# A change to a kernel

A Trainium2 kernel in raw Bass. Each change is traced through the code before it is run; then its result is given, and at the end why.

## The inputs

The reference program's inputs, by name, type and shape:

~~~text
x: float32 [8, 512, 512]
ctx_1024: float32 [8, 512, 512]
g_xattn: float32 [1]
g_ffn: float32 [1]
L0_xattn_Wq: float32 [1024, 512]
L0_xattn_bq: float32 [1024]
L0_xattn_Wk: float32 [1024, 512]
L0_xattn_bk: float32 [1024]
L0_xattn_Wv: float32 [1024, 512]
L0_xattn_bv: float32 [1024]
L0_xattn_Wo: float32 [512, 1024]
L0_ffn_w1: float32 [2048, 512]
L0_ffn_conv_w: float32 [2048, 1, 3]
L0_ffn_conv_b: float32 [2048]
L0_ffn_w2: float32 [512, 2048]
~~~

## The kernel

This version passes the check below. Parts that the changes do not touch are left out, as marked.

~~~python
from contextlib import ExitStack
import concourse.bass as bass
from concourse import mybir
P = 128
ALU = mybir.AluOpType
ACT = mybir.ActivationFunctionType
F32 = mybir.dt.float32
F32R = mybir.dt.float32r
BF16 = mybir.dt.bfloat16
AX_X = mybir.AxisListType.X
NB, S, D = 8, 512, 512
H, DK = 16, 64
HD = H * DK
F = 2048
DC = D // P
# ... lines 16 to 21 stand in the diff
UNITS = 2 * H
TASKS = []
for _p in range(NP):
    TASKS.append((4 * _p, 1, "K", (_p + 1) % NP, (_p + 1) // NP))
    TASKS.append((4 * _p + 2, 1, "Q", (_p + 1) % NP, (_p + 1) // NP))
    TASKS.append((4 * _p + 3, 1, "V", (_p + 2) % NP, (_p + 2) // NP))
TASKS += [(27, 0, "X", 0, 1), (28, 0, "X", 1, 1), (29, 0, "X", 2, 1), (29, 1, "X", 3, 1)]
TASKS.sort(key=lambda t: t[:2])
# ... lines 30 to 37 stand in the diff
    if isinstance(value, int) and value <= 0:
        return
    eng.wait_ge(sem, value)
def wait_apart(eng, sem, value):
    eng.wait_ge(sem, value)
    eng.nop(nofuse=True)
def over_batches(eng, body):
    body(Batch(0, first=True))
    with eng.Fori(1, NB - 1) as b:
        body(Batch(b))
    body(Batch(NB - 1, last=True))
def attention_pass(nc, x, ctx_t, wq_t, wk_t, wv_t, bq, bk, bv, ident_dram, context_dram):
    with ExitStack() as stack:
        def sb(name, shape, dt):
            return stack.enter_context(nc.sbuf_tensor(name, shape, dt))
        def sem(name):
            return stack.enter_context(nc.semaphore(name))
        scores = stack.enter_context(nc.psum_tensor("scores", [P, 2, 2, S], F32))
        turned = stack.enter_context(nc.psum_tensor("turned", [P, 2, TC, P], F32))
        proj = stack.enter_context(nc.psum_tensor("proj", [P, S], F32))
# ... lines 58 to 73 left out
        ident = sb("ident_sb", [P, P], F32)
# ... lines 75 to 79 left out
        consts_in = sem("consts_in")
        half_set, bias_scaled = sem("half_set"), sem("bias_scaled")
        stage_in = [sem("stage_in0"), sem("stage_in1")]
        weight_high, weight_low = sem("weight_high"), sem("weight_low")
        x_in = sem("x_in")
        ct_in = [sem("ct_in0"), sem("ct_in1")]
        ct_high, ct_low = sem("ct_high"), sem("ct_low")
        stats_done, var_done, rstd_done, xn_done = sem("stats_done"), sem("var_done"), sem("rstd_done"), sem("xn_done")
        mean_done = sem("mean_done")
        task_done, task_high, task_low = sem("task_done"), sem("task_high"), sem("task_low")
        k_copied = [sem("k_copied0"), sem("k_copied1")]
        scores_done, max_done, exp_done = sem("scores_done"), sem("max_done"), sem("exp_done")
        inv_done, probs_done = sem("inv_done"), sem("probs_done")
        turned_done, pt_high, pt_low = sem("turned_done"), sem("pt_high"), sem("pt_low")
        pv_done, low_rows_done, context_done = sem("pv_done"), sem("low_rows_done"), sem("context_done")
        stored = [sem("stored0"), sem("stored1")]
# ... lines 96 to 120 left out
        def free_v(eng, bt, which, ahead):
            if bt is not None:
                wait(eng, pv_done, bt.upto(H, ahead * H + 4 * (which // 2) - 4))
        def free_pair(eng, bt, which, ahead):
            if bt is not None:
                wait(eng, scores_done, bt.upto(UNITS, ahead * UNITS + 4 * (which - 1)))
        block = stack.enter_context(nc.Block())
        @block.sync
        def _(sp):
            sp.dma_start(x_sb[:], x[0].rearrange("(t p) d -> p t d", p=P)).then_inc(x_in, 16)
            sp.dma_start(ident[:], ident_dram).then_inc(consts_in, 16)
            sp.dma_start(bq_sb[:], bq).then_inc(consts_in, 16)
            sp.dma_start(bk_sb[:], bk).then_inc(consts_in, 16)
            sp.dma_start(bv_sb[:], bv).then_inc(consts_in, 16)
            for i, (w, c) in enumerate(order):
                wait(sp, weight_low, i - 1)
                stage = probs[:, i % 2].rearrange("p a s -> p (a s)")
                sp.dma_start(stage, w_dram[w][c * P:(c + 1) * P, :]).then_inc(stage_in[i % 2], 16)
                if i < 2:
                    sp.dma_start(ct_raw[:, i], ctx_t[0, i * P:(i + 1) * P, :]).then_inc(ct_in[i], 16)
            for c in (2, 3):
                wait(sp, ct_low, c - 1)
# ... lines 143 to 149 left out
            def body(bt):
                for u in range(UNITS):
                    if not bt.last:
                        if u == 2:
                            sp.wait_ge(task_done, done_tasks(bt, "X", TC - 1))
                            sp.dma_start(x_sb[:], x[bt.b + 1].rearrange("(t p) d -> p t d", p=P)).then_inc(x_in, 16)
                        if u in (4, 5):
                            sp.wait_ge(ct_low, bt.upto(DC, u - 1))
                            sp.dma_start(ct_raw[:, u % 2], ctx_t[bt.b + 1, (u - 4) * P:(u - 3) * P, :]).then_inc(ct_in[u % 2], 16)
                        if u == 25:
                            for c in (2, 3):
                                sp.wait_ge(ct_low, bt.upto(DC, DC + c - 1))
                                sp.dma_start(ct_raw[:, c % 2], ctx_t[bt.b + 1, c * P:(c + 1) * P, :]).then_inc(ct_in[c % 2], 16)
                    for n, kind, which, ahead in tasks_of(bt, u, 0) + tasks_of(bt, u, 1):
                        if kind == "K":
                            copy_k(bt, task_count(bt, n), which, ahead)
                    if u % 4 == 1 and not (bt.first and u == 1):
                        store(bt, u // 4 - 1)
                if bt.last:
                    store(bt, NP - 1)
# ... lines 170 to 177 left out
        def _(pool):
# ... lines 179 to 183 left out
            def context_low(base, c):
                pool.wait_ge(ct_high, base + c + 1)
                pool.tensor_tensor(ctL[:, c], ct_raw[:, c % 2], ctH[:, c].bitcast(F32), ALU.subtract).then_inc(ct_low, 1)
# ... lines 187 to 195 left out
            def body(bt):
                for u in range(UNITS):
                    normalise(bt, u)
                    if not bt.last:
                        if u == 14:
                            inverse_deviation(bt.b + 1)
                        if u in (24, 25):
                            for c in (2 * (u - 24), 2 * (u - 24) + 1):
                                context_low(bt.b * DC + DC, c)
            over_batches(pool, body)
        @block.scalar
        def _(act):
            def copy_scaled(out, in_, scale):
                return act.activation(out, in_, ACT.Copy, scale=scale)
            def context_high(base, c, count):
                act.wait_ge(ct_in[c % 2], base * 8 + 16 * (c // 2 + 1))
                if count is not None:
                    act.wait_ge(task_done, count)
                act.copy(ctH[:, c], ct_raw[:, c % 2]).then_inc(ct_high, 1)
# ... lines 215 to 240 left out
            def exponentials(bt, u):
# ... lines 242 to 244 left out
                for q in range(2):
                    act.activation(probs[:, u % 2, q], scores[:, u % 2, q], ACT.Exp, bias=neg_max[:, u % 2, q:q + 1],
                                   accum_out=row_sum[:, u % 2, q:q + 1]).then_inc(exp_done, 1)
# ... lines 248 to 257 left out
            def body(bt):
                for u in range(UNITS):
                    if u % 2 == 1 and not (bt.first and u == 1):
                        upper_rows(bt, u // 2 - 1)
                    if not (bt.first and u == 0):
                        turned_high(bt, u - 1)
                    for n, kind, which, ahead in tasks_of(bt, u, 0):
                        high_part(bt, task_count(bt, n), kind, which, ahead)
                    for n, kind, which, ahead in tasks_of(bt, u, 1):
                        high_part(bt, task_count(bt, n), kind, which, ahead)
                    if not (bt.last and u == UNITS - 1):
                        exponentials(bt, u + 1)
                    if u in (24, 25) and not bt.last:
                        last_reader = next(n for n, t in enumerate(TASKS) if t[2:] == ("K", NP - 1, 0))
                        for c in (2 * (u - 24), 2 * (u - 24) + 1):
                            context_high(bt.b * DC + DC, c, task_count(bt, last_reader))
                if bt.last:
                    turned_high(bt, UNITS - 1)
                    upper_rows(bt, H - 1)
            over_batches(act, body)
        @block.vector
        def _(dve):
            def layer_norm_stats(n):
                dve.wait_ge(x_in, n * 16 + 16)
                for t in range(TC):
                    ins = dve.bn_stats(stats[:, t], x_sb[:, t])
                ins.then_inc(stats_done, 1)
                wait_apart(dve, stats_done, n + 1)
                for t in range(TC):
                    ins = dve.bn_aggr(mean_var[:, t], stats[:, t])
# ... lines 288 to 295 left out
            def low_part(bt, count, kind, which, ahead):
# ... lines 297 to 301 left out
                elif kind == "V":
                    for t in range(2):
                        src = proj[:, t * 4 * DK:(t + 1) * 4 * DK].rearrange("p (h d) -> p h d", h=4)
                        ins = dve.tensor_tensor(v_part(which, 1)[:, t], src, v_part(which, 0)[:, t].bitcast(F32), ALU.subtract)
                    ins.then_inc(task_low, 1)
                else:
# ... lines 308 to 311 left out
                    for head, rows in ((0, lo), (1, hi)):
                        ins = dve.scalar_tensor_tensor(dst[head], proj[rows], bias[rows, p], src[rows, a, head].bitcast(F32),
# ... lines 314 to 336 left out
            def add_context(bt, h):
                dve.wait_ge(low_rows_done, bt.upto(H, h + 1))
                if h % 2 == 0:
                    wait(dve, stored[h // 2 % 2], bt.upto(16 * NP // 2, 16 * (h // 4)))
                rows = slice(64 * (h % 2), 64 * (h % 2) + 64)
                dve.scalar_tensor_tensor(context[rows, h // 2 % 2], out_acc[0:64], bv_sb[:, h % H:h % H + 1], low_rows[:],
                                         ALU.add, ALU.add).then_inc(context_done, 1)
            row_max(Batch(0), 0)
            def body(bt):
# ... lines 346 to 368 left out
        def _(pe):
# ... lines 370 to 372 left out
            def project(bt, count, kind, which, ahead):
                wait(pe, task_high, count - 1)
                wait(pe, task_low, count - 1)
# ... lines 376 to 379 left out
                elif kind == "V":
                    if ahead or bt is None:
                        pe.wait_ge(ct_low, DC if bt is None else bt.upto(DC, 2 * DC))
# ... lines 383 to 399 left out
            pe.wait_ge(consts_in, 64)
# ... lines 401 to 404 left out
            def score(bt, u):
                h = u // 2
                head, a = h % 2, h // 2 % 2
                wait(pe, exp_done, bt.upto(2 * UNITS, 2 * u - 2))
                if u % 4 == 0:
                    pe.wait_ge(task_low, task_upto(bt, "Q", h // 2))
                    pe.wait_ge(k_copied[a], bt.upto(32 * NP // 2, 32 * (h // 4 + 1)))
# ... lines 412 to 421 left out
            def turn(bt, u):
                pe.wait_ge(probs_done, bt.upto(2 * UNITS, 2 * u + 2))
                wait(pe, pt_high, bt.upto(UNITS, u))
                wait(pe, pt_low, bt.upto(UNITS, u))
# ... lines 426 to 429 left out
            def weigh(bt, h):
# ... lines 431 to 434 left out
                wait(pe, context_done, bt.upto(H, h))
# ... lines 436 to 441 left out
            def body(bt):
                for u in range(UNITS):
                    if u % 2 == 1 and not (bt.first and u == 1):
                        weigh(bt, u // 2 - 1)
                    if scores_first(u):
                        score(bt, u + 1)
                    if not (bt.first and u == 0):
                        turn(bt, u - 1)
                    for n, kind, which, ahead in tasks_of(bt, u, 0):
                        project(bt, task_count(bt, n), kind, which, ahead)
                    if not scores_first(u) and not (bt.last and u == UNITS - 1):
                        score(bt, u + 1)
                    for n, kind, which, ahead in tasks_of(bt, u, 1):
                        project(bt, task_count(bt, n), kind, which, ahead)
                if bt.last:
                    turn(bt, UNITS - 1)
                    weigh(bt, H - 1)
            over_batches(pe, body)
def mlp_pass(nc, x, context_dram, wo_t, w1_t, w2_t, conv_w, conv_b, g_xattn, g_ffn, ident_dram, ident16_dram, out):
    with ExitStack() as stack:
        def sb(name, shape, dt):
            return stack.enter_context(nc.sbuf_tensor(name, shape, dt))
        def sem(name):
            return stack.enter_context(nc.semaphore(name))
        down_acc = stack.enter_context(nc.psum_tensor("down_acc", [P, TC, D], F32))
        wo_acc = stack.enter_context(nc.psum_tensor("wo_acc", [P, D], F32))
        up_acc = stack.enter_context(nc.psum_tensor("up_acc", [P, 2, S], F32))
        misc = stack.enter_context(nc.psum_tensor("misc", [P, S], F32))
        woH, woL = sb("woH", [P, NP, D], F32R), sb("woL", [P, NP, D], F32R)
        w1q, w2q = sb("w1q", [P, DC, F], BF16), sb("w2q", [P, FC, D], BF16)
        c_raw = sb("c_raw", [P, 2, S], F32)
        cH, cL = sb("cH", [P, NP, S], F32R), sb("cL", [P, NP, S], F32R)
        x1 = sb("x1", [P, 2, TC, D], F32)
        xn = sb("xn", [P, 2, D], F32)
# ... lines 476 to 482 stand in the diff
        act_q = sb("act_q", [P, FC, S], BF16)
        act_max = sb("act_max", [P, 2, S], F32)
# ... lines 485 to 497 stand in the diff
        c_in = [sem(f"c_in{i}") for i in range(2)]
        c_high, c_low = sem("c_high"), sem("c_low")
        x_in = [sem("x_in_m0"), sem("x_in_m1")]
        wo_done, x1_done, var_done, rstd_done = sem("wo_done"), sem("x1_done"), sem("var_done_m"), sem("rstd_done_m")
        xq_done, xqT_turned, xqT_done = sem("xq_done"), sem("xqT_turned"), sem("xqT_done")
        up_diag, up_spread, up_scale_done = sem("up_diag"), sem("up_spread"), sem("up_scale_done")
        up_done, hidden_done, products_done, left_added, conv_done, act_done = (
            sem("up_done"), sem("hidden_done"), sem("products_done"), sem("left_added"), sem("conv_done"), sem("act_done"))
        act_max_done, max_turned, max_read = sem("act_max_done"), sem("max_turned"), sem("max_read")
        down_diag, down_spread, down_quant_done = sem("down_diag"), sem("down_spread"), sem("down_quant_done")
        scaled_even, scaled_odd, act_q_done = sem("scaled_even"), sem("scaled_odd"), sem("act_q_done")
# ... lines 509 to 556 stand in the diff
                    sp.dma_start(rows[t], x1[:, par, t]).then_inc(stored[par], 16)
            def store_count(bt, par, of):
                return bt.upto(8 * TC, 8 * TC if par == 1 else 0)
            over_batches2(sp, body)
            for a in range(2):
                sp.wait_ge(stored[a], 16 * TC * NB // 2)
        @block.gpsimd
        def _(pool):
            pool.memset(minus_half[:], -0.5).then_inc(half_set, 1)
            pool.memset(ones[:], 1.0).then_inc(ones_set, 1)
            pool.memset(hidden[:], 0.0).then_inc(zeros_set, 1)
            pool.wait_ge(half_set, 1)
            def context_low(n, c):
                pool.wait_ge(c_high, n * NP + c + 1)
                pool.tensor_tensor(cL[:, c], c_raw[:, c % 2], cH[:, c].bitcast(F32), ALU.subtract).then_inc(c_low, 1)
            def inverse_deviation(n, t):
                pool.wait_ge(var_done, n * TC + t + 1)
                pool.tensor_tensor(rstd[:, t:t + 1], var_eps[:, t:t + 1], minus_half[:, t:t + 1], ALU.pow).then_inc(rstd_done, 1)
            for c in range(NP):
# ... lines 576 to 601 stand in the diff
                wait(act, wo_done, count)
                act.copy(cH[:, c], c_raw[:, c % 2]).then_inc(c_high, 1)
            def copy_xqT(n, par, t):
                act.wait_ge(xqT_turned, n * TC + t + 1)
                cols = misc[:].bitcast(BF16)[:, 0:D].rearrange("p (c q) -> p c q", c=DC)
                act.copy(xqT[:, par, :, t * P:(t + 1) * P], cols).then_inc(xqT_done, 1)
            def copy_up_scale(n):
                act.wait_ge(up_spread, n + 1)
                wait(act, hidden_done, n * FC)
                act.copy(up_scale[:], misc[:]).then_inc(up_scale_done, 1)
            for c in range(NP):
# ... lines 613 to 651 stand in the diff
            class Chain:
                def __init__(self, before):
                    self.before, self.n = before, 0
                def then(self, ins, apart=False):
                    self.n += 1
                    ins.then_inc(dve_step, 1)
                    (wait_apart if apart else wait)(dve, dve_step, self.before + self.n)
            def add_attention(chain, n, par, t):
                dve.wait_ge(wo_done, n * TC + t + 1)
                if t == 0:
                    dve.wait_ge(x_in[par], (n + 1 + (par == 0)) * 8)
                dve.scalar_tensor_tensor(x1[:, par, t], wo_acc[:], tanh_gates[:, 0:1], x1[:, par, t], ALU.mult, ALU.add).then_inc(x1_done, 1)
# ... lines 664 to 666 left out
                dve.tensor_scalar(var_eps[:, t:t + 1], mean_var[:, t, 1:2], LN_EPS, None, ALU.add).then_inc(var_done, 1)
            def quantise_tile(chain, n, par, t):
                dve.wait_ge(rstd_done, n * TC + t + 1)
                tile, col = xn[:, t % 2], slice(t, t + 1)
                chain.then(dve.tensor_scalar(tile, x1[:, par, t], mean_var[:, t, 0:1], rstd[:, col], ALU.subtract, ALU.mult))
                chain.then(dve.tensor_reduce(up_max[:, col], tile, AX_X, ALU.max, apply_absolute_value=True))
                chain.then(dve.tensor_scalar(up_step[:, col], up_max[:, col], QUANT_EPS, 1 / 127, ALU.max, ALU.mult))
                chain.then(dve.reciprocal(up_inv[:, col], up_step[:, col]))
                dve.tensor_scalar(up_gain[:, col], up_step[:, col], w_mean[:, 0:1], None, ALU.mult)
                chain.then(dve.tensor_scalar(tile, tile, up_inv[:, col], ROUND, ALU.mult, ALU.add))
# ... lines 677 to 703 stand in the diff
            quantise_weight(1, w2q)
# ... lines 705 to 766 stand in the diff
                    if t == 0:
                        dve.wait_ge(down_done, bt.upto(1, 1))
                    dve.scalar_tensor_tensor(x1[:, par, t], down_acc[:, t], out_gain[:, t:t + 1], x1[:, par, t], ALU.mult, ALU.add).then_inc(out_done, 1)
            over_batches2(dve, body)
        @block.tensor
        def _(pe):
            def wo_tile(n, t):
                if t == 0:
                    pe.wait_ge(c_low, n * NP + NP)
                wait(pe, x1_done, n * TC + t)
# ... lines 777 to 782 left out
            def turn_xq(n, t):
                pe.wait_ge(xq_done, n * TC + t + 1)
                if t > 0:
                    pe.wait_ge(xqT_done, n * TC + t)
                else:
                    wait(pe, down_quant_done, n - 1)
                out = misc[:].bitcast(BF16)
                for c in range(DC):
                    mm = pe.transpose(out[:, c * P:(c + 1) * P], xq[:, t, c * P:(c + 1) * P], ident16[:])
                mm.then_inc(xqT_turned, 1)
# ... lines 793 to 817 stand in the diff
                    wait(pe, out_done, bt.upto(TC, 0))
                for t in range(TC):
                    mm = pe.matmul(down_acc[:, t], act_q[:, f, t * P:(t + 1) * P], w2q[:, f], start=(f == 0), stop=(f == FC - 1))
# ... lines 821 to 844 stand in the diff
    context_dram = nc.dram_tensor("context_dram", [NB * NP, P, S], F32).ap()
    attention_pass(nc, x, ctx_t, wq_t, wk_t, wv_t, bq, bk, bv, ident, context_dram)
    mlp_pass(nc, x, context_dram, wo_t, w1_t, w2_t, conv_w, conv_b, g_xattn, g_ffn, ident, ident16, out)
def kernel(x, ctx_1024, g_xattn, g_ffn, L0_xattn_Wq, L0_xattn_bq, L0_xattn_Wk, L0_xattn_bk, L0_xattn_Wv, L0_xattn_bv,
           L0_xattn_Wo, L0_ffn_w1, L0_ffn_conv_w, L0_ffn_conv_b, L0_ffn_w2):
    import ml_dtypes
    import numpy as np
    import concourse.bacc as bacc
# ... lines 853 to 876 left out
~~~

## The check

Each version is built for the chip and then run in the instruction-level simulator with its race detector on. The run must end, and the outputs must be finite and agree with the reference within bounds. A version can fail by a data race, a semaphore race, a deadlock, NaN or inf, wrong values, a read of memory that it has not written, or a refusal by the build. The simulator fills memory that was never written with NaN and refuses most reads of bytes that still belong to an earlier tile.

## Change 1, to the kernel above

~~~diff
--- before.py
+++ after.py
@@ -16,6 +16,8 @@
 TC = S // P
 NP = H // 2
 FC = F // P
+UP_AHEAD = 6
+WP = 4
 LN_EPS = 1e-5
 QUANT_EPS = 1e-5
 ROUND = 1.5 * 2.0**23
@@ -30,8 +32,8 @@
 FIRST_TASKS = [t for t in TASKS if t[4] == 1]
 NFIRST, NTASKS = len(FIRST_TASKS), len(TASKS)
 class Batch:
-    def __init__(self, b, first=False, last=False):
-        self.b, self.first, self.last = b, first, last
+    def __init__(self, b, first=False, last=False, two_ahead=True):
+        self.b, self.first, self.last, self.two_ahead = b, first, last, two_ahead
     def upto(self, per_batch, n):
         return self.b * per_batch + n
 def wait(eng, sem, value):
@@ -476,7 +478,7 @@
         xq = sb("xq", [P, TC, D], BF16)
         xqT = sb("xqT", [P, 2, DC, S], BF16)
         up_scale, down_quant = sb("up_scale", [P, S], F32), sb("down_quant", [P, S], F32)
-        diag = sb("diag", [P, TC, P], F32)
+        up_diag_sb, down_diag_sb = sb("up_diag_sb", [P, TC, P], F32), sb("down_diag_sb", [P, TC, P], F32)
         hidden = sb("hidden", [P, 2, S + 2], F32)
         conv, left_tap = sb("conv", [P, 2, S], F32), sb("left_tap", [P, 2, S], F32)
         act_out = sb("act_out", [P, FC, S], F32)
@@ -485,13 +487,14 @@
         ident, ident16, ones = sb("ident_m", [P, P], F32), sb("ident16_m", [P, P], BF16), sb("ones", [P, P], F32)
         taps, conv_bias = sb("taps", [P, FC, 3], F32), sb("conv_bias", [P, FC], F32)
         gates, tanh_gates = sb("gates", [P, 2], F32), sb("tanh_gates", [P, 2], F32)
-        part_sum, abs_sum = sb("part_sum", [P, 2, 32], F32), sb("abs_sum", [P, 2], F32)
+        abs_sum, abs_total = sb("abs_sum", [P, 2, WP], F32), sb("abs_total", [P, 2], F32)
         w_mean, w_inv, down_gain = sb("w_mean", [P, 2], F32), sb("w_inv", [P, 2], F32), sb("down_gain", [P, 1], F32)
         stats, mean_var = sb("stats_m", [P, TC, 6], F32), sb("mean_var_m", [P, TC, 2], F32)
         var_eps, rstd, minus_half = sb("var_eps_m", [P, TC], F32), sb("rstd_m", [P, TC], F32), sb("minus_half_m", [P, TC], F32)
         up_max, up_step, up_inv, up_gain = (sb(n, [P, TC], F32) for n in ("up_max", "up_step", "up_inv", "up_gain"))
         down_max, down_step, down_inv, out_gain = (sb(n, [P, TC], F32) for n in ("down_max", "down_step", "down_inv", "out_gain"))
-        consts_in, w_in, w_free = sem("consts_m"), sem("w_in"), sem("w_free")
+        consts_in, w_free = sem("consts_m"), sem("w_free")
+        w_in = [sem(f"w_in{c}") for c in range(WP)]
         wo_in, wo_high, wo_low = sem("wo_in"), sem("wo_high"), sem("wo_low")
         w_summed, w_total, w_ready = sem("w_summed"), sem("w_total"), sem("w_ready")
         zeros_set, half_set, ones_set, gates_done = sem("zeros_set"), sem("half_set_m"), sem("ones_set"), sem("gates_done")
@@ -509,48 +512,57 @@
         down_done, out_done = sem("down_done"), sem("out_done")
         stored = [sem("stored_m0"), sem("stored_m1")]
         dve_step = sem("dve_step")
-        WO_AFTER = {4 + 3 * t: t for t in range(TC)}
-        ADD_AFTER = {6 + 3 * t: t for t in range(TC)}
-        QUANTISE_AFTER = {min(7 + 3 * t, FC - 1): t for t in range(TC)}
-        TURN_AFTER = {min(8 + 3 * t, FC - 1): t for t in range(TC)}
+        WO_AFTER = {UP_AHEAD + t: t for t in range(TC)}
+        ADD_AFTER = {UP_AHEAD + 1 + t: t for t in range(TC)}
+        QUANTISE_AFTER = {UP_AHEAD + 2 + t: t for t in range(TC)}
+        TURN_AFTER = {UP_AHEAD + 3 + t: t for t in range(TC)}
+        SPLIT_AFTER = {11: (0, 1), 12: (2, 3), 13: (4, 5)}
+        SPLIT_LAST = (6, 7)
         stage = act_out[:].rearrange("p c s -> p (c s)")
         wo_stage = act_q[:].rearrange("p c s -> p (c s)").bitcast(F32).rearrange("p (c d) -> p c d", c=NP)
         block = stack.enter_context(nc.Block())
         def over_batches2(eng, body):
             body(Batch(0, first=True), 0)
-            with eng.Fori(0, (NB - 2) // 2) as two:
+            with eng.Fori(0, (NB - 4) // 2) as two:
                 body(Batch(two * 2 + 1), 1)
                 body(Batch(two * 2 + 2), 0)
-            body(Batch(NB - 1, last=True), 1)
+            body(Batch(NB - 3), 1)
+            body(Batch(NB - 2, two_ahead=False), 0)
+            body(Batch(NB - 1, last=True, two_ahead=False), 1)
         @block.sync
         def _(sp):
             def load_context(n, c):
                 wait(sp, c_low, n * NP + c - 1)
                 sp.dma_start(c_raw[:, c % 2], context_dram[n * NP + c]).then_inc(c_in[c % 2], 16)
-            for c in range(NP):
-                sp.dma_start(wo_stage[:, c], wo_t[c * P:(c + 1) * P, :]).then_inc(wo_in, 16)
+            w1_stage = stage.rearrange("p (c f) -> p c f", c=DC)
+            w2_stage = stage.rearrange("p (c d) -> p c d", c=FC)
+            sp.dma_start(gates[:, 0:1], g_xattn).then_inc(consts_in, 16)
+            sp.dma_start(gates[:, 1:2], g_ffn).then_inc(consts_in, 16)
+            for c in range(WP):
+                sp.dma_start(w1_stage[:, c], w1_t[c * P:(c + 1) * P, :]).then_inc(w_in[c], 16)
+            sp.dma_start(wo_stage, wo_t.rearrange("(c p) d -> p c d", p=P)).then_inc(wo_in, 16)
+            for c in range(2):
+                load_context(0, c)
             sp.dma_start(ident[:], ident_dram).then_inc(consts_in, 16)
             sp.dma_start(ident16[:], ident16_dram).then_inc(consts_in, 16)
             sp.dma_start(taps[:], conv_w).then_inc(consts_in, 16)
             sp.dma_start(conv_bias[:], conv_b).then_inc(consts_in, 16)
-            sp.dma_start(gates[:, 0:1], g_xattn).then_inc(consts_in, 16)
-            sp.dma_start(gates[:, 1:2], g_ffn).then_inc(consts_in, 16)
-            for c in range(2):
-                load_context(0, c)
             sp.dma_start(x1[:, 0], x[0].rearrange("(t p) d -> p t d", p=P)).then_inc(x_in[0], 16)
-            sp.dma_start(stage.rearrange("p (c f) -> p c f", c=DC), w1_t.rearrange("(c p) f -> p c f", p=P)).then_inc(w_in, 16)
             for c in range(2, NP):
                 load_context(0, c)
             sp.wait_ge(w_free, 1)
-            sp.dma_start(stage.rearrange("p (c d) -> p c d", c=FC), w2_t.rearrange("(c p) d -> p c d", p=P)).then_inc(w_in, 16)
+            for c in range(WP):
+                n = FC // WP
+                sp.dma_start(w2_stage[:, c * n:(c + 1) * n], w2_t[c * n * P:(c + 1) * n * P, :].rearrange("(c p) d -> p c d", p=P)).then_inc(w_in[c], 16)
+            for c in range(NP):
+                load_context(1, c)
             def body(bt, par):
                 if not bt.last:
-                    for c in range(2):
-                        load_context(bt.b + 1, c)
                     wait(sp, stored[1 - par], store_count(bt, par, 1 - par))
                     sp.dma_start(x1[:, 1 - par], x[bt.b + 1].rearrange("(t p) d -> p t d", p=P)).then_inc(x_in[1 - par], 16)
-                    for c in range(2, NP):
-                        load_context(bt.b + 1, c)
+                if bt.two_ahead:
+                    for c in range(NP):
+                        load_context(bt.b + 2, c)
                 for t in range(TC):
                     sp.wait_ge(out_done, bt.upto(TC, t + 1))
                     rows = out[bt.b].rearrange("(t p) d -> t p d", p=P)
@@ -576,26 +588,45 @@
                 context_low(0, c)
             for t in range(TC):
                 inverse_deviation(0, t)
-            def add_left_tap(bt, f):
-                pool.wait_ge(products_done, bt.upto(FC, f + 1))
+            for c in range(NP):
+                context_low(1, c)
+            def add_left_tap(n, f):
+                pool.wait_ge(products_done, n * FC + f + 1)
                 pool.tensor_tensor(conv[:, f % 2], conv[:, f % 2], left_tap[:, f % 2], ALU.add).then_inc(left_added, 1)
+            for f in range(UP_AHEAD):
+                add_left_tap(0, f)
             def body(bt, par):
-                for f in range(FC):
-                    add_left_tap(bt, f)
-                    if 2 * f < NP and not bt.last:
-                        context_low(bt.b + 1, 2 * f)
-                        context_low(bt.b + 1, 2 * f + 1)
+                for f in range(UP_AHEAD, FC):
+                    add_left_tap(bt.b, f)
+                    if f in SPLIT_AFTER and bt.two_ahead:
+                        for c in SPLIT_AFTER[f]:
+                            context_low(bt.b + 2, c)
                     if f in ADD_AFTER and not bt.last:
                         inverse_deviation(bt.b + 1, ADD_AFTER[f])
+                if not bt.last:
+                    add_left_tap(bt.b + 1, 0)
+                    add_left_tap(bt.b + 1, 1)
+                if bt.two_ahead:
+                    for c in SPLIT_LAST:
+                        context_low(bt.b + 2, c)
                 pool.wait_ge(down_quant_done, bt.upto(1, 1))
                 for f in range(1, FC, 2):
                     pool.tensor_tensor(act_out[:, f], act_out[:, f], down_quant[:], ALU.mult).then_inc(scaled_odd, 1)
+                    if 1 < f // 2 + 1 < UP_AHEAD and not bt.last:
+                        add_left_tap(bt.b + 1, f // 2 + 1)
             over_batches2(pool, body)
         @block.scalar
         def _(act):
+            def magnitudes(i, c, junk):
+                act.wait_ge(w_in[c], 16 * (i + 1))
+                piece = slice(c * D * F // P // WP, (c + 1) * D * F // P // WP)
+                junk = junk[:].rearrange("p c s -> p (c s)")
+                act.activation(junk[:, piece], stage[:, piece], ACT.Abs, accum_out=abs_sum[:, i, c:c + 1]).then_inc(w_summed, 1)
+            for c in range(WP):
+                magnitudes(0, c, w1q)
             act.wait_ge(consts_in, 96)
             act.activation(tanh_gates[:], gates[:], ACT.Tanh).then_inc(gates_done, 1)
-            act.wait_ge(wo_in, 16 * NP)
+            act.wait_ge(wo_in, 16)
             act.copy(woH[:], wo_stage).then_inc(wo_high, 1)
             def context_high(n, c, count):
                 act.wait_ge(c_in[c % 2], 64 * n + 16 * (c // 2 + 1))
@@ -613,39 +644,60 @@
                 context_high(0, c, 0)
             for t in range(TC):
                 copy_xqT(0, 0, t)
+                if t == 1:
+                    for c in range(WP):
+                        magnitudes(1, c, w2q)
             copy_up_scale(0)
-            def tap_products(bt, f):
-                act.wait_ge(hidden_done, bt.upto(FC, f + 1))
+            for c in range(NP):
+                context_high(1, c, TC)
+            def tap_products(n, f):
+                act.wait_ge(hidden_done, n * FC + f + 1)
                 act.activation(left_tap[:, f % 2], hidden[:, f % 2, 0:S], ACT.Copy, scale=taps[:, f, 0:1])
-                wait(act, act_done, bt.upto(FC, f - 1))
+                wait(act, act_done, n * FC + f - 1)
                 act.activation(conv[:, f % 2], hidden[:, f % 2, 1:S + 1], ACT.Identity, bias=conv_bias[:, f:f + 1],
                                scale=taps[:, f, 1:2]).then_inc(products_done, 1)
-            def silu(bt, f):
-                act.wait_ge(conv_done, bt.upto(FC, f + 1))
-                if f == 0 and bt.first:
-                    act.wait_ge(w_free, 2)
-                if f == 0:
-                    wait(act, act_q_done, bt.upto(FC, 0))
+            def silu(n, f, first=False):
+                act.wait_ge(conv_done, n * FC + f + 1)
+                if first:
+                    if f == 0:
+                        act.wait_ge(w_free, 2)
+                elif f < UP_AHEAD:
+                    act.wait_ge(act_q_done, n * FC - FC + f + 1)
+                elif f == UP_AHEAD:
+                    act.wait_ge(act_q_done, n * FC)
                 act.activation(act_out[:, f], conv[:, f % 2], ACT.Silu).then_inc(act_done, 1)
+            for f in range(UP_AHEAD):
+                if f >= 2:
+                    silu(0, f - 2, True)
+                tap_products(0, f)
             def body(bt, par):
-                for f in range(FC):
-                    if f >= 2:
-                        silu(bt, f - 2)
-                    tap_products(bt, f)
-                    if 2 * f < NP and not bt.last:
-                        context_high(bt.b + 1, 2 * f, bt.upto(TC, TC))
-                        context_high(bt.b + 1, 2 * f + 1, bt.upto(TC, TC))
-                    if f in TURN_AFTER and f < FC - 1 and not bt.last:
+                for f in range(UP_AHEAD, FC):
+                    silu(bt.b, f - 2, bt.first)
+                    tap_products(bt.b, f)
+                    if f in SPLIT_AFTER and bt.two_ahead:
+                        for c in SPLIT_AFTER[f]:
+                            context_high(bt.b + 2, c, bt.upto(TC, 2 * TC))
+                    if f in TURN_AFTER and not bt.last:
                         copy_xqT(bt.b + 1, 1 - par, TURN_AFTER[f])
-                silu(bt, FC - 2)
-                silu(bt, FC - 1)
-                if not bt.last:
-                    copy_xqT(bt.b + 1, 1 - par, TC - 1)
+                silu(bt.b, FC - 2, bt.first)
+                if not bt.last:
                     copy_up_scale(bt.b + 1)
+                silu(bt.b, FC - 1, bt.first)
+                if not bt.last:
+                    tap_products(bt.b + 1, 0)
+                if bt.two_ahead:
+                    for c in SPLIT_LAST:
+                        context_high(bt.b + 2, c, bt.upto(TC, 2 * TC))
+                if not bt.last:
+                    tap_products(bt.b + 1, 1)
                 act.wait_ge(down_spread, bt.upto(1, 1))
                 wait(act, scaled_even, bt.upto(FC // 2, 0))
                 wait(act, scaled_odd, bt.upto(FC // 2, 0))
                 act.copy(down_quant[:], misc[:]).then_inc(down_quant_done, 1)
+                if not bt.last:
+                    for f in range(2, UP_AHEAD):
+                        silu(bt.b + 1, f - 2)
+                        tap_products(bt.b + 1, f)
             over_batches2(act, body)
         @block.vector
         def _(dve):
@@ -677,27 +729,27 @@
                 wait(dve, xqT_turned, n * TC + t + 1 - TC)
                 dve.tensor_scalar(xq[:, t], tile, ROUND, None, ALU.subtract).then_inc(xq_done, 1)
                 if t == 0:
-                    wait(dve, down_quant_done, n - 1)
-                ins = dve.tensor_scalar(diag[:, t], ident[:], up_gain[:, col], None, ALU.mult)
+                    wait(dve, up_scale_done, n)
+                ins = dve.tensor_scalar(up_diag_sb[:, t], ident[:], up_gain[:, col], None, ALU.mult)
                 if t == TC - 1:
                     ins.then_inc(up_diag, 1)
             head = Chain(0)
+            def quantise_weight(i, wq):
+                dve.wait_ge(w_total, i + 1)
+                head.then(dve.tensor_reduce(abs_total[:, i:i + 1], down_acc[:, i, 0:WP], AX_X, ALU.add))
+                head.then(dve.tensor_scalar(w_mean[:, i:i + 1], abs_total[:, i:i + 1], 1.0 / (D * F), QUANT_EPS, ALU.mult, ALU.max))
+                head.then(dve.reciprocal(w_inv[:, i:i + 1], w_mean[:, i:i + 1]))
+                head.then(dve.tensor_scalar(stage, stage, w_inv[:, i:i + 1], ROUND, ALU.mult, ALU.add))
+                wq = wq[:].rearrange("p c s -> p (c s)")
+                dve.tensor_scalar(wq, stage, ROUND, 1.0, ALU.subtract, ALU.min).then_inc(w_free, 1)
+                dve.wait_ge(w_free, i + 1)
+                dve.tensor_scalar(wq, wq, -1.0, None, ALU.max).then_inc(w_ready, 1)
+            quantise_weight(0, w1q)
             dve.wait_ge(consts_in, 96)
             dve.wait_ge(zeros_set, 1)
             dve.wait_ge(wo_high, 1)
             dve.tensor_tensor(woL[:], wo_stage, woH[:].bitcast(F32), ALU.subtract).then_inc(wo_low, 1)
             dve.wait_ge(gates_done, 1)
-            def quantise_weight(i, wq):
-                dve.wait_ge(w_in, 16 + 16 * i)
-                head.then(dve.tensor_reduce(part_sum[:, i], stage.rearrange("p (a b) -> p a b", a=32), AX_X, ALU.add, apply_absolute_value=True))
-                dve.tensor_reduce(abs_sum[:, i:i + 1], part_sum[:, i], AX_X, ALU.add).then_inc(w_summed, 1)
-                dve.wait_ge(w_total, i + 1)
-                head.then(dve.tensor_scalar(w_mean[:, i:i + 1], misc[:, 0:1], 1.0 / (D * F), QUANT_EPS, ALU.mult, ALU.max))
-                head.then(dve.reciprocal(w_inv[:, i:i + 1], w_mean[:, i:i + 1]))
-                head.then(dve.tensor_scalar(stage, stage, w_inv[:, i:i + 1], ROUND, ALU.mult, ALU.add))
-                head.then(dve.tensor_scalar(stage, stage, ROUND, 1.0, ALU.subtract, ALU.min))
-                dve.tensor_scalar(wq[:].rearrange("p c s -> p (c s)"), stage, -1.0, None, ALU.max).then_inc(w_free, 1)
-            quantise_weight(0, w1q)
             for t in range(TC):
                 add_attention(head, 0, 0, t)
                 quantise_tile(head, 0, 0, t)
@@ -705,62 +757,69 @@
             head.then(dve.tensor_scalar(down_gain[:], w_mean[:, 1:2], tanh_gates[:, 1:2], None, ALU.mult))
             HEAD = head.n
             OWN, AHEAD = 6, 7 * TC
-            def scale_hidden(bt, f):
-                dve.wait_ge(up_done, bt.upto(FC, f + 1))
+            def scale_hidden(n, f):
+                dve.wait_ge(up_done, n * FC + f + 1)
                 if f == 0:
-                    dve.wait_ge(up_scale_done, bt.upto(1, 1))
-                wait(dve, conv_done, bt.upto(FC, f - 1))
+                    dve.wait_ge(up_scale_done, n + 1)
+                wait(dve, conv_done, n * FC + f - 1)
                 dve.tensor_tensor(hidden[:, f % 2, 1:S + 1], up_acc[:, f % 2], up_scale[:], ALU.mult).then_inc(hidden_done, 1)
-            def add_right_tap(bt, f):
-                dve.wait_ge(left_added, bt.upto(FC, f + 1))
+            def add_right_tap(n, f):
+                dve.wait_ge(left_added, n * FC + f + 1)
                 dve.scalar_tensor_tensor(conv[:, f % 2], hidden[:, f % 2, 2:S + 2], taps[:, f, 2:3], conv[:, f % 2],
                                          ALU.mult, ALU.add).then_inc(conv_done, 1)
+            for f in range(UP_AHEAD):
+                if f >= 2:
+                    add_right_tap(0, f - 2)
+                scale_hidden(0, f)
             def largest(slot, begin, end):
                 return dve.tensor_reduce(act_max[:, slot], act_out[:, begin:end].rearrange("p f s -> p s f"), AX_X, ALU.max,
                                          apply_absolute_value=True)
             def body(bt, par):
                 chain = Chain(bt.upto(OWN + AHEAD, HEAD))
-                for f in range(FC):
-                    if f >= 2:
-                        add_right_tap(bt, f - 2)
-                    scale_hidden(bt, f)
-                    if f == 11:
+                for f in range(UP_AHEAD, FC):
+                    add_right_tap(bt.b, f - 2)
+                    scale_hidden(bt.b, f)
+                    if f == 12:
                         dve.wait_ge(act_done, bt.upto(FC, 8))
                         largest(0, 0, 8)
                     if f == 15:
-                        dve.wait_ge(act_done, bt.upto(FC, 12))
-                        chain.then(largest(1, 8, 12))
+                        dve.wait_ge(act_done, bt.upto(FC, 13))
+                        chain.then(largest(1, 8, 13))
                         chain.then(dve.tensor_tensor(act_max[:, 0], act_max[:, 0], act_max[:, 1], ALU.max))
                     if f in ADD_AFTER and not bt.last:
                         add_attention(chain, bt.b + 1, 1 - par, ADD_AFTER[f])
-                    if f in QUANTISE_AFTER and f < FC - 1 and not bt.last:
+                    if f in QUANTISE_AFTER and not bt.last:
                         quantise_tile(chain, bt.b + 1, 1 - par, QUANTISE_AFTER[f])
-                add_right_tap(bt, FC - 2)
-                add_right_tap(bt, FC - 1)
-                if not bt.last:
-                    quantise_tile(chain, bt.b + 1, 1 - par, TC - 1)
+                add_right_tap(bt.b, FC - 2)
+                add_right_tap(bt.b, FC - 1)
+                if not bt.last:
+                    scale_hidden(bt.b + 1, 0)
                 dve.wait_ge(act_done, bt.upto(FC, FC))
-                chain.then(largest(1, 12, 16))
+                chain.then(largest(1, 13, 16))
                 dve.tensor_tensor(act_max[:, 0], act_max[:, 0], act_max[:, 1], ALU.max).then_inc(act_max_done, 1)
                 if not bt.last:
-                    dve.wait_ge(up_scale_done, bt.upto(1, 2))
+                    scale_hidden(bt.b + 1, 1)
                 dve.wait_ge(max_turned, bt.upto(1, 1))
-                ins = dve.tensor_reduce(down_max[:], misc[:].rearrange("p (t k) -> p t k", t=TC), AX_X, ALU.max)
-                chain.then(ins)
+                chain.then(dve.tensor_reduce(down_max[:], misc[:].rearrange("p (t k) -> p t k", t=TC), AX_X, ALU.max))
                 chain.then(dve.tensor_scalar(down_step[:], down_max[:], QUANT_EPS, 1 / 127, ALU.max, ALU.mult))
                 chain.then(dve.reciprocal(down_inv[:], down_step[:]))
+                for t in range(TC):
+                    ins = dve.tensor_scalar(down_diag_sb[:, t], ident[:], down_inv[:, t:t + 1], None, ALU.mult)
+                ins.then_inc(down_diag, 1)
                 dve.tensor_scalar(out_gain[:], down_step[:], down_gain[:], None, ALU.mult)
-                for t in range(TC):
-                    ins = dve.tensor_scalar(diag[:, t], ident[:], down_inv[:, t:t + 1], None, ALU.mult)
-                ins.then_inc(down_diag, 1)
+                if not bt.last:
+                    add_right_tap(bt.b + 1, 0)
+                    scale_hidden(bt.b + 1, 2)
                 dve.wait_ge(down_quant_done, bt.upto(1, 1))
-                for f in range(FC):
-                    if f % 2 == 0:
-                        dve.tensor_tensor(act_out[:, f], act_out[:, f], down_quant[:], ALU.mult).then_inc(scaled_even, 1)
-                        wait_apart(dve, scaled_even, bt.upto(FC // 2, f // 2 + 1))
-                    else:
-                        wait_apart(dve, scaled_odd, bt.upto(FC // 2, f // 2 + 1))
+                for f in range(0, FC, 2):
+                    dve.tensor_tensor(act_out[:, f], act_out[:, f], down_quant[:], ALU.mult).then_inc(scaled_even, 1)
+                    if 0 < f // 2 < UP_AHEAD - 2 and not bt.last:
+                        add_right_tap(bt.b + 1, f // 2)
+                        scale_hidden(bt.b + 1, f // 2 + 2)
+                    wait_apart(dve, scaled_even, bt.upto(FC // 2, f // 2 + 1))
                     dve.tensor_scalar(act_q[:, f], act_out[:, f], ROUND, ROUND, ALU.add, ALU.subtract).then_inc(act_q_done, 1)
+                    wait_apart(dve, scaled_odd, bt.upto(FC // 2, f // 2 + 1))
+                    dve.tensor_scalar(act_q[:, f + 1], act_out[:, f + 1], ROUND, ROUND, ALU.add, ALU.subtract).then_inc(act_q_done, 1)
                 if not bt.last:
                     assert chain.n == OWN + AHEAD
                 for t in range(TC):
@@ -793,25 +852,30 @@
             def spread_up_scale(n):
                 pe.wait_ge(up_diag, n + 1)
                 pe.wait_ge(xqT_done, n * TC + TC)
-                pe.matmul(misc[:], ones[:], diag[:].rearrange("p t k -> p (t k)"), start=True, stop=True).then_inc(up_spread, 1)
+                pe.matmul(misc[:], ones[:], up_diag_sb[:].rearrange("p t k -> p (t k)"), start=True, stop=True).then_inc(up_spread, 1)
+            def total_magnitude(i):
+                pe.wait_ge(w_summed, (i + 1) * WP)
+                pe.matmul(down_acc[:, i, 0:WP], ones[:], abs_sum[:, i], start=True, stop=True).then_inc(w_total, 1)
             pe.wait_ge(ones_set, 1)
             pe.wait_ge(consts_in, 96)
-            pe.wait_ge(w_summed, 1)
-            pe.matmul(misc[:, 0:1], ones[:], abs_sum[:, 0:1], start=True, stop=True).then_inc(w_total, 1)
+            total_magnitude(0)
             pe.wait_ge(wo_low, 1)
             for t in range(TC):
                 wo_tile(0, t)
-            for t in range(TC):
-                turn_xq(0, t)
+                if t > 0:
+                    turn_xq(0, t - 1)
+            total_magnitude(1)
+            turn_xq(0, TC - 1)
             spread_up_scale(0)
-            pe.wait_ge(w_summed, 2)
-            pe.wait_ge(up_scale_done, 1)
-            pe.matmul(misc[:, 0:1], ones[:], abs_sum[:, 1:2], start=True, stop=True).then_inc(w_total, 1)
-            def up(bt, par, f):
-                wait(pe, hidden_done, bt.upto(FC, f - 1))
+            def up(n, par, f):
+                wait(pe, hidden_done, n * FC + f - 1)
                 for c in range(DC):
                     mm = pe.matmul(up_acc[:, f % 2], w1q[:, c, f * P:(f + 1) * P], xqT[:, par, c], start=(c == 0), stop=(c == DC - 1))
                 mm.then_inc(up_done, 1)
+            pe.wait_ge(w_ready, 1)
+            for f in range(UP_AHEAD):
+                up(0, 0, f)
+            pe.wait_ge(w_ready, 2)
             def down(bt, f):
                 pe.wait_ge(act_q_done, bt.upto(FC, f + 1))
                 if f == 0:
@@ -821,24 +885,29 @@
                 if f == FC - 1:
                     mm.then_inc(down_done, 1)
             def body(bt, par):
-                for f in range(FC):
-                    up(bt, par, f)
-                    if f in TURN_AFTER and f < FC - 1 and not bt.last:
+                for f in range(UP_AHEAD, FC):
+                    up(bt.b, par, f)
+                    if f in TURN_AFTER and not bt.last:
                         turn_xq(bt.b + 1, TURN_AFTER[f])
                     if f in WO_AFTER and not bt.last:
                         wo_tile(bt.b + 1, WO_AFTER[f])
                 if not bt.last:
-                    turn_xq(bt.b + 1, TC - 1)
                     spread_up_scale(bt.b + 1)
+                    up(bt.b + 1, 1 - par, 0)
+                    up(bt.b + 1, 1 - par, 1)
                     pe.wait_ge(up_scale_done, bt.upto(1, 2))
                 pe.wait_ge(act_max_done, bt.upto(1, 1))
                 for t in range(TC):
                     mm = pe.transpose(misc[:, t * P:(t + 1) * P], act_max[:, 0, t * P:(t + 1) * P], ident[:])
                 mm.then_inc(max_turned, 1)
+                if not bt.last:
+                    up(bt.b + 1, 1 - par, 2)
                 pe.wait_ge(down_diag, bt.upto(1, 1))
-                pe.matmul(misc[:], ones[:], diag[:].rearrange("p t k -> p (t k)"), start=True, stop=True).then_inc(down_spread, 1)
+                pe.matmul(misc[:], ones[:], down_diag_sb[:].rearrange("p t k -> p (t k)"), start=True, stop=True).then_inc(down_spread, 1)
                 for f in range(FC):
                     down(bt, f)
+                    if f % 2 and f // 2 + 3 < UP_AHEAD and not bt.last:
+                        up(bt.b + 1, 1 - par, f // 2 + 3)
             over_batches2(pe, body)
 def gated_cross_attention_block(nc, x, ctx_t, wq_t, wk_t, wv_t, bq, bk, bv, wo_t, w1_t, w2_t, conv_w, conv_b,
                                 g_xattn, g_ffn, ident, ident16, out):
~~~

### Trace

1. Hunks in order.
 - Constants: UP_AHEAD=6, WP=4.
 - Batch gains `two_ahead`.
 - `diag` is split into `up_diag_sb` and `down_diag_sb`.
 - `part_sum` becomes `abs_sum [P,2,WP]` and `abs_total`; `w_in` becomes four semaphores.
 - Schedules move to f=6..12. Context split goes two batches ahead; the loop covers two fewer batches.
 - SP: w1 and w2 arrive in four pieces, wo in one DMA, context 1 in the head.
 - Pool, ACT, DVE, PE: the first six f of the next batch run in the tail of the current one.
 - Weight sums: ACT Abs with accum_out, totals in `down_acc` rather than `misc`.

2. Space. KiB per partition: woH, woL 32; w1q, w2q 32; c_raw 4; cH, cL 32; x1 16; xn 4; xq 4; xqT 8; scales 4; two diags 4; conv, left_tap 8; act_out 32; act_q 16; act_max 4; hidden 4 plus 16 bytes. That is 204 KiB = 208896, plus 16, plus ident, ident16 and ones 1280, plus about 640 of small tensors: 210832 bytes. The Trainium skill's SBUF page leaves about 208 KiB, 212992. It fits, with some 2 KiB for padding.

3. Weight head. Piece c is `c*D*F//P//WP` = 2048c, matching w1_stage row c and four w2 rows. ACT waits `w_in[c]` at 16, then 32. Is the junk output into w1q overwritten safely? DVE writes w1q after `w_total` 1, which follows `w_summed` 4, all four Abs. For i=1, w2 DMAs wait `w_free` 1, raised by the last DVE read of stage. `w_ready` 1 and 2 gate w1q and w2q readers on PE. The operands are legal: an fp32 matmul with N=4 into one bank, then a reduce from one PSUM input.

4. PSUM of the totals: rows 0 and 1 of `down_acc` are different banks. total(1) writes bank 1 while DVE may read bank 0 only. First `down` waits act_q_done, far behind quantise_weight(1) on DVE.

5. Head liveness. SP: load_context(0,2..7) needs ACT's context_high(0) and pool's lows, which need only wo and the magnitudes. Then `w_free` 1, w2 pieces, load_context(1). ACT does copy_xqT 0, 1, magnitudes(1), copy 2. PE does turn 0, 1, 2, total(1), turn 3; turn 2 needs xqT_done 2, met before magnitudes. Total(1) needs w_summed 8. No cycle. ACT context_high(1,c,TC) waits wo_done 4, met.

6. Is misc guarded at turn_xq(1,0), where `wait(pe, down_quant_done, n - 1)` is 0 and skipped? It waits xq_done 5, and DVE reached that after scale_hidden(0,0), which waited up_scale_done 1. ACT's read has ended.

7. Middle of batch b, n=b+1. PE wo_tile(t) at f=6+t waits x1_done 4n+t, from DVE add at f=6+t, after scale_hidden(6+t), whose up precedes wo_tile. Pool deviation at 7+t, DVE quantise at 8+t, PE turn at 9+t. All forward. up_diag_sb is rewritten after `up_scale_done, n`, which follows the earlier spread. Chain count: largest, tensor_tensor, largest, down_max, step, inverse = 6 = OWN.

8. Context two ahead. SPLIT at f=11..13 waits wo_done 4b+8, all of n=b+1, and wo_tile(3) was at f=9. So cH and cL are free. c=6 and c=7 load on c_low 8(b+2)+5 and 8(b+2)+6, available after f=13. Batches: 0; 1..4 in two trips; 5, 6, 7. Loads for 2..7 come from 0..5; 6 and 7 have two_ahead False. c_raw slots stay guarded by `c - 1`.

9. Tail order, with n=b+1. ACT: silu 14, copy_up_scale(n) (hidden_done 16n, set at f=15; up_spread from PE), silu 15, tap(n,0), context 6 and 7, tap(n,1), down_quant, silu and tap 2..5. DVE: right taps 14, 15, scale(n,0), max, scale(n,1), diag, right(n,0), scale(n,2), then the loop. scale(n,0) needs up_done from PE's up(n,0), which waits hidden_done 16n-1. hidden[0] needs conv_done 16n-1, f=14. Both met. tap(n,1) needs scale(n,1), with no dependence on pool's context 6. Pool left taps 0 and 1 follow. DVE right(n,0) needs left 1. down_spread follows PE's up(n,2), which needs hidden_done 16n+1. Open throughout.

10. The interleaved quantise loop. DVE f=0: act_q 0, then 1 after scaled_odd 1. PE down 0, 1, then up(n,3). DVE f=2: right 1, scale 3. ACT silu(n,0) needs act_q_done 16b+1; tap 2; pool at f=3 multiplies, then left 2. DVE f=4: right 2 needs that left, and scale 4 needs up 4 after down 3, act_q_done 4 from f=2. DVE f=6: right 3 needs left 4 (pool f=5, tap 3 after silu 1, whose right 1 is done), scale 5 needs up 5 after down 5. Pool f=9 left 5 needs tap 5, after silu 3, whose right 3 is done at DVE f=6. DVE f=10 needs pool f=11, behind left 5. No cycle.

11. Does early silu(n,f) overwrite live act_out? f=0..5 waits `n * FC - FC + f + 1`, and act_q_done rises in f order, after the scaled product was read. Largest scans ended before act_max_done. At f=6 the wait is 16n; later ones follow in ACT order. In batch 0 w_free 2 protects the stage bytes. down_quant is rewritten only after all scaled counts.

12. Buffer parity across the new boundary: up_acc f=0 waits hidden_done 16n-1, f=14, same bank; conv 0 waits act_done 16n-1. left_tap f is free through hidden_done, which follows conv_done and left_added of f-2. xqT[1-par] is rewritten by copy at f=9, long after up(b-1,15), proved by hidden_done.

13. `out_gain` now comes after the down_diag increment. Its reader comes after DVE waits on scaled_even from later DVE instructions. The Trainium skill calls the VectorE queue strict FIFO, and its stale-read warning concerns consecutive ops; intervening ops and semaphore waits separate these. down_diag_sb's next write comes after down_quant_done of the former batch. misc for the max transpose waits up_scale_done b+2; batch 7 has no such wait, and there ACT's down_quant read of misc in batch 6 ended before the act_q_done that PE's `down` waited for.

14. Values: min to 1 in bf16, then max to -1. Integers rounded to bf16 below -1 stay below -1, so the clamp is unchanged. Abs sums through fp32 accumulators match the mean closely.

15. Forecast: no fault was found. The riskiest new access is silu of the next batch into act_out while the present one is being quantised; `act.wait_ge(act_q_done, n * FC - FC + f + 1)` closes it. Residual risk lies in left-out lines and the SBUF margin. A pass is expected.

Verdict before the run: it passes the check (chance of passing: 83 in 100).

### Result

The version passed the check.

## Why change 1 passed

A near version failed with a semaphore race:

~~~text
SemaphoreRace: Activation (I-8335) waits for semaphore $136 w_in >= 16, which can be met by SP (I-7446) (incremented it to 16) and also by SP (I-7449) (incremented it to 64): on hardware the wait may pass after either.
~~~

From that version to this one:

~~~diff
--- before.py
+++ after.py
@@ -494,5 +494,6 @@
         up_max, up_step, up_inv, up_gain = (sb(n, [P, TC], F32) for n in ("up_max", "up_step", "up_inv", "up_gain"))
         down_max, down_step, down_inv, out_gain = (sb(n, [P, TC], F32) for n in ("down_max", "down_step", "down_inv", "out_gain"))
-        consts_in, w_in, w_free = sem("consts_m"), sem("w_in"), sem("w_free")
+        consts_in, w_free = sem("consts_m"), sem("w_free")
+        w_in = [sem(f"w_in{c}") for c in range(WP)]
         wo_in, wo_high, wo_low = sem("wo_in"), sem("wo_high"), sem("wo_low")
         w_summed, w_total, w_ready = sem("w_summed"), sem("w_total"), sem("w_ready")
@@ -539,5 +540,5 @@
             sp.dma_start(gates[:, 1:2], g_ffn).then_inc(consts_in, 16)
             for c in range(WP):
-                sp.dma_start(w1_stage[:, c], w1_t[c * P:(c + 1) * P, :]).then_inc(w_in, 16)
+                sp.dma_start(w1_stage[:, c], w1_t[c * P:(c + 1) * P, :]).then_inc(w_in[c], 16)
             sp.dma_start(wo_stage, wo_t.rearrange("(c p) d -> p c d", p=P)).then_inc(wo_in, 16)
             for c in range(2):
@@ -553,5 +554,5 @@
             for c in range(WP):
                 n = FC // WP
-                sp.dma_start(w2_stage[:, c * n:(c + 1) * n], w2_t[c * n * P:(c + 1) * n * P, :].rearrange("(c p) d -> p c d", p=P)).then_inc(w_in, 16)
+                sp.dma_start(w2_stage[:, c * n:(c + 1) * n], w2_t[c * n * P:(c + 1) * n * P, :].rearrange("(c p) d -> p c d", p=P)).then_inc(w_in[c], 16)
             for c in range(NP):
                 load_context(1, c)
@@ -618,5 +619,5 @@
         def _(act):
             def magnitudes(i, c, junk):
-                act.wait_ge(w_in, 16 * (i * WP + c + 1))
+                act.wait_ge(w_in[c], 16 * (i + 1))
                 piece = slice(c * D * F // P // WP, (c + 1) * D * F // P // WP)
                 junk = junk[:].rearrange("p c s -> p (c s)")
~~~

The place that could most easily have broken is the weight load, now four DMAs in flight at once. The version gives each piece its own semaphore, `w_in = [sem(f"w_in{c}") for c in range(WP)]`. Piece c increments `w_in[c]` by 16, and ACT waits `act.wait_ge(w_in[c], 16 * (i + 1))` before `magnitudes(i, c, junk)` reads that piece. The second increment of each semaphore is issued only after `sp.wait_ge(w_free, 1)`. That follows `w_total` 1 and hence all four first Abs reads, so value 16 can come only from the w1 piece.

The near version used one `w_in` for all four and waited `16 * (i * WP + c + 1)`. Its message says the wait for 16 can be met by I-7446 (to 16) and also by I-7449 (to 64): the first and the fourth increment of 16. The DMA page states the rule: the increments of several DMAs in flight mix on a shared semaphore, so 16 may arrive before the first piece has fully landed, and each in-flight buffer that is waited for separately needs its own semaphore. The message shows the checker enforcing the same. The rest of the change is closed by waits such as `act.wait_ge(act_q_done, n * FC - FC + f + 1)`.

On a chip. No chip run of this version is shown, and a pass in the simulator leaves that open.

The trace in hindsight. The forecast was right. Step 3 decided it: it followed `w_in[c]` at 16 and 32 and the `w_free` 1 gate, though it did not say why one shared semaphore would fail.

Step 11 is loose: "Largest scans ended before act_max_done" holds in DVE queue order, and PE's wait on `act_max_done` leads to the later quantising. Step 9's "DVE: right taps 14, 15, scale(n,0), max, scale(n,1), diag" recounts correctly, as do the chain total 6 and the eight context splits. Some steps have slips that change no conclusion. Step 5 says the first contexts need "only wo and the magnitudes", but ACT also waits `act.wait_ge(consts_in, 96)`, whose DMAs SP issues without a wait ahead of `load_context(0, 2)`. Step 7's "DVE add at f=6+t" holds for t from 1 to 3; for t=0 the count 4n comes from the former batch's last add. Steps 9 and 10 mix counts and tap numbers: "left 1" and "left 4" are counts of `left_added`, that is left taps 0 and 3.

Steps 5, 7 and 8 lean on lines left out, such as the rest of `wo_tile` and `add_attention`. The pass settles the 2 KiB space doubt of step 2 for the build.

To carry over. When one load is cut into several DMAs in flight together and each piece is waited for separately, check that each piece has its own semaphore and that its next increment is ordered after the earlier wait or after the increments that the wait counted.
